# A change to a kernel

A Trainium2 kernel in raw Bass. Each change is traced through the code before it is run; then its result is given, and at the end why.

## The inputs

From the reference program:

~~~python
kernel_name = 'mk_decoder_postln_d1_seqx_r4_f1ebf5'
~~~

The reference program's inputs, by name, type and shape:

~~~text
x: float32 [16, 256, 512]
ctx_2048: float32 [16, 256, 512]
L0_attn_Wq: float32 [512, 512]
L0_attn_Wk: float32 [512, 128]
L0_attn_Wv: float32 [512, 128]
L0_attn_Wo: float32 [512, 512]
L0_xattn_Wi: float32 [1536, 16]
L0_xattn_bi: float32 [16]
L0_xattn_Wf: float32 [1536, 16]
L0_xattn_bf: float32 [16]
L0_xattn_ln_scale: float32 [512]
L0_ffn_router_w: float32 [16, 512]
L0_ffn_router_bias: float32 [16]
L0_ffn_Wu: float32 [16, 512, 256]
L0_ffn_Wg: float32 [16, 512, 256]
L0_ffn_Wd: float32 [16, 256, 512]
L0_ffn_Su: float32 [1, 512, 512]
L0_ffn_Sg: float32 [1, 512, 512]
L0_ffn_Sd: float32 [1, 512, 512]
~~~

## The kernel

This version passes the check below. Parts that the changes do not touch are left out, as marked.

~~~python
import math
from contextlib import ExitStack
import numpy as np
import concourse.bass as bass
from concourse import mybir
F32 = mybir.dt.float32
F32R = mybir.dt.float32r
I32 = mybir.dt.int32
U32 = mybir.dt.uint32
ALU = mybir.AluOpType
ACT = mybir.ActivationFunctionType
AX = mybir.AxisListType
P = 128
B, S, D = 16, 256, 512
ST = S // P
KC = D // P
H, HD, KV = 16, 32, 4
GQ = H // KV
QKV = D + 2 * KV * HD
QKH = H + KV
ROT = HD // 2
PAIRS = H // 2
HALF = H // 2
VA = HD + 1
# ... lines 25 to 33 left out
SCALE = 1.0 / math.sqrt(HD)
# ... lines 35 to 39 left out
        self.sem, self.per = sem, per
    def at(self, b, n):
        return b * self.per + n
def wait(eng, signal, b, n, rest=None):
    value = signal.at(b, n)
    if isinstance(value, int) and value == 0:
        return
    if rest is not None and not isinstance(value, int):
        register, met = rest
        eng.reg_mov(register, value)
        eng.wait_ge(met, 1)
        value = register
    eng.wait_ge(signal.sem, value)
# ... lines 53 to 55 left out
    def __call__(self, ins, rest=None):
# ... lines 57 to 61 left out
def bcast(ap, shape):
    return ap.unsqueeze(len(ap.shape)).to_broadcast(shape)
def decoder_layer(nc, x, xT, ctx_in, ctxT, wqkv, wo, gate_w, gate_b, ln_scale, router_w, router_b,
                  expert_ug, expert_d, su, sg, sd,
                  rope_cos, rope_sin, ident, mask, before, iota, out):
    x2_dram = nc.dram_tensor("x2_rows", [N, D], F32).ap()
    base_dram = nc.dram_tensor("base_rows", [N, D], F32).ap()
    xs_dram = nc.dram_tensor("sorted_rows", [MT * P, D], F32).ap()
    ys_dram = nc.dram_tensor("expert_rows", [MT * P, D], F32).ap()
# ... lines 71 to 81 left out
def attention_and_mlstm(nc, x, xT, ctx_in, ctxT, wqkv, wo, gate_w, gate_b, ln_scale, router_w, router_b,
                        su, sg, sd, rope_cos, rope_sin, ident, mask,
                        x2_dram, base_dram, xs_dram, logits, choice):
    with ExitStack() as ctx:
        def sb(name, shape, dt=F32):
            return ctx.enter_context(nc.sbuf_tensor(name, shape, dt))
        def sig(name, per):
            return Signal(ctx.enter_context(nc.semaphore(name)), per)
        wqkv_sb = sb("wqkv_sb", [P, KC, QKV])
        wo_sb = sb("wo_sb", [P, KC, D])
        su_sb = sb("su_sb", [P, KC, SF])
        sg_sb = sb("sg_sb", [P, KC, SF])
        sd_sb = sb("sd_sb", [P, SC, D])
        rw_sb = sb("rw_sb", [P, KC, E])
        rb_sb = sb("rb_sb", [P, E])
        lns_sb = sb("lns_sb", [P, D])
        cos_sb = sb("cos_sb", [P, ST, ROT])
        sin_sb = sb("sin_sb", [P, ST, 2, ROT // 2])
        id_sb = sb("id_sb", [P, P])
        idr_sb = sb("idr_sb", [P, P], F32R)
        mask_sb = sb("mask_sb", [P, P])
        maskr_sb = sb("maskr_sb", [P, P], F32R)
        gb_sb = sb("gb_sb", [48, 1])
        gw_raw = sb("gw_raw", [P, 3 * KC, 2, H])
        gw_hi = sb("gw_hi", [P, 2 * KC, P], F32R)
        gw_lo = sb("gw_lo", [P, 2 * KC, P], F32R)
        ones_row = sb("ones_row", [H, S])
        eps_half = sb("eps_half", [P, 2 * H])
        xT_sb = sb("xT_sb", [P, KC, S])
        x_sb = sb("x_sb", [P, ST, D])
# ... lines 112 to 118 stand in the diff
        k_stack = sb("k_stack", [98, KV, S], F32R)
        smax = sb("smax", [P, H, ST])
# ... lines 121 to 127 stand in the diff
        rstd1 = sb("rstd1", [P, ST])
        x1T_hi, x1T_lo = qkT_hi[:, 0:KC, :], qkT_lo[:, 0:KC, :]
        ctxT_sb = sb("ctxT_sb", [P, KC, S])
        ctxT_hi = sb("ctxT_hi", [P, KC, S], F32R)
        ctxT_lo = sb("ctxT_lo", [P, KC, S], F32R)
        ctx_sb = sb("ctx_sb", [P, ST, H, VA])
        mq_stack = sb("mq_stack", [100, H, S], F32R)
        mk_stack = sb("mk_stack", [100, H, S], F32R)
        spare = probs[:, :, :, :, :].rearrange("p a b t s -> p (a b t) s")
        g_tmp = spare[0:H, 0:3, :]
        g_cumf, g_in, g_max, g_log = (spare[0:H, k, :] for k in range(3, 7))
        gates = spare[0:48, 7, :]
        g_hi = sb("g_hi", [H, S], F32R)
        g_lo = sb("g_lo", [H, S], F32R)
        gm_hi = sb("gm_hi", [H, S], F32R)
        gm_lo = sb("gm_lo", [H, S], F32R)
        floor = sb("floor", [P, ST, H])
        decay = sb("decay", [P, 2, 384])
        weighted = sb("weighted", [P, 3, 384])
# ... lines 147 to 154 stand in the diff
        mv2 = sb("mv2", [P, ST, 2])
# ... lines 156 to 162 stand in the diff
        tanh_sb = sb("tanh_sb", [P, S])
        silu_sb = sb("silu_sb", [P, S])
        hT = sb("hT", [P, SC, S])
        gw_f = hT[:, :, :].rearrange("p c (a n) -> p (c a) n", n=P)
        ps = ctx.enter_context(nc.psum_tensor("ps", [P, 8, 512], F32))
        w_in = sig("w_in", 16 * 16)
        fill_out = sig("fill_out", 16)
        consts = sig("consts", 1)
        fills = sig("fills", 1)
        gsum = sig("gsum", 1)
        gwhi = sig("gwhi", 1)
        gwlo = sig("gwlo", 1)
        pro = sig("pro", 1)
        xT_in, x_in, ctxT_in, ctx_row_in = sig("xT_in", 16), sig("x_in", 16), sig("ctxT_in", 16), sig("ctx_row_in", 32)
        qkv_ready = sig("qkv_ready", ST)
        pass_done = sig("pass_done", ST)
        rope_step = sig("rope_step", ST)
        rope_done = sig("rope_done", ST)
        qkT_ready = sig("qkT_ready", 2)
        qk_hi_done, qk_lo_done = sig("qk_hi_done", 2), sig("qk_lo_done", 2)
        q_in, k_in = sig("q_in", 12 * 16), sig("k_in", 12 * 16)
        s_ready, smax_done = sig("s_ready", H), sig("smax_done", H)
# ... lines 185 to 192 stand in the diff
        x1T_ready, x1T_hi_done, x1T_lo_done = sig("x1T_ready", 1), sig("x1T_hi_done", 1), sig("x1T_lo_done", 1)
        ctx_hi_done, ctx_lo_done = sig("ctx_hi_done", 1), sig("ctx_lo_done", 1)
        mk_in = sig("mk_in", 12 * 16)
        mq_in = sig("mq_in", 12 * 16)
        gates_ready, gates_done = sig("gates_ready", 1), sig("gates_done", 1)
        gabs_done, gexp_done, gln_done = sig("gabs_done", 1), sig("gexp_done", 1), sig("gln_done", 1)
        g_step, g_rows, row_in = sig("g_step", 6), sig("g_rows", 1), sig("row_in", 64)
        glog_ready, floor_done = sig("glog_ready", 1), sig("floor_done", 1)
        qk2_ready, decay_ready = sig("qk2_ready", H), sig("decay_ready", H)
        decay_done, weighted_done = sig("decay_done", H), sig("weighted_done", H)
        av2_head = sig("av2_head", H)
        mrden_step, mh_done = sig("mrden_step", 8), sig("mh_done", 2)
        hmean_step, hmean_done = sig("hmean_step", 1), sig("hmean_done", 1)
        hsub_done, hsq_done = sig("hsub_done", 1), sig("hsq_done", 1)
        hvar_step, hvar_done = sig("hvar_step", 1), sig("hvar_done", 1)
        hrstd_done, y_step, y_done = sig("hrstd_done", 1), sig("y_step", 2), sig("y_done", 1)
# ... lines 209 to 216 left out
        ctx_v = ctx_in.rearrange("(b t p) (h d) -> b t p h d", t=ST, p=P, d=HD)
# ... lines 218 to 234 left out
        def _(sp):
            loads = [(wqkv_sb[:, :, :], wqkv), (wo_sb[:, :, :], wo), (su_sb[:, :, :], su), (sg_sb[:, :, :], sg),
                     (sd_sb[:, :, :], sd), (rw_sb[:, :, :], router_w), (rb_sb[:, :], router_b.partition_broadcast(P)),
                     (lns_sb[:, :], ln_scale.partition_broadcast(P)), (cos_sb[:, :, :], rope_cos),
                     (sin_sb[:, :, :, :], rope_sin), (id_sb[:, :], ident), (mask_sb[:, :], mask),
# ... lines 240 to 244 left out
            def stack(dst, hi, lo, chunk, done, order):
                for row, part in enumerate(order):
                    src = hi if part == "hi" else lo
                    for j in range(GQ):
                        if chunk is None:
                            d, s = dst[32 * row:32 * row + 32, j::GQ, :], src[32 * j:32 * j + 32, 0:KC, :]
# ... lines 251 to 253 left out
            Q_ROWS, K_ROWS = ("hi", "hi", "lo"), ("hi", "lo", "hi")
            def body(b, y, more):
# ... lines 256 to 272 left out
                if b is not None:
# ... lines 274 to 277 left out
                    stack(k_stack, qkT_hi, qkT_lo, KC, k_in, K_ROWS)
                    wait(sp, m_hi_done, b, 1)
                    wait(sp, m_lo_done, b, 1)
                    for row, src in ((96, m_hi), (97, m_lo)):
                        sp.dma_start(q_stack[row:row + 1, :, :].bitcast(F32), src[:, :].bitcast(F32))\
                            .then_inc(m_in.sem, 16)
                    if y is not None:
                        wait(sp, decay_ready, y, H)
                    wait(sp, ctx_hi_done, b, 1)
                    wait(sp, ctx_lo_done, b, 1)
                    stack(mk_stack, ctxT_hi, ctxT_lo, None, mk_in, K_ROWS)
            run(sp, body)
        @block.gpsimd
        def _(pool):
            rest = (pool.alloc_register("rest"), consts.sem)
            nc.gpsimd.memset(gb_sb[:, :], 0.0).then_inc(consts.sem, 1)
# ... lines 294 to 300 stand in the diff
            xs_v = xs_dram.rearrange("(t p) d -> p t d", p=P)
            zero_rows = sq[:, 0, :, :].rearrange("p h d -> p (h d)").unsqueeze(1).to_broadcast([P, FILL, D])
            for t in range(0, MT, FILL):
                pool.dma_start(xs_v[:, t:t + FILL, :], zero_rows).then_inc(fill_out.sem, 16)
            pool.dma_start(x_sb[:, :, :], x_v[0]).then_inc(x_in.sem, 16)
            pool.dma_start(ctxT_sb[:, :, :], ctxT[0]).then_inc(ctxT_in.sem, 16)
            pool.wait_ge(pro.sem, 4)
            pool.wait_ge(w_in.sem, 15 * 16)
            for g in range(2):
                nc.gpsimd.tensor_copy(gw_f[:, 0:KC, 32 * g:32 * g + H], gw_raw[:, 0:KC, g, :]).then_inc(gsum.sem, 1)
                nc.gpsimd.tensor_tensor(gw_f[:, KC:2 * KC, 32 * g:32 * g + H], gw_raw[:, KC:2 * KC, g, :],
                                        gw_raw[:, 2 * KC:3 * KC, g, :], ALU.add).then_inc(gsum.sem, 1)
            def body(b, y, more):
                if b is not None:
                    wait(pool, ctxT_in, b, 16)
                    if y is not None:
# ... lines 317 to 327 left out
                    for t in range(ST):
                        pool.dma_start(ctx_sb[:, t, :, 0:HD], ctx_v[b, t] if isinstance(b, int) else
# ... lines 330 to 349 left out
                if y is not None:
                    wait(pool, base_done, y, ST, rest=rest)
                    pool.dma_start(one(base_v, y), base[:, :, :]).then_inc(base_out.sem, 16)
# ... lines 353 to 358 left out
            body(None, B - 1, False)
            pool.wait_ge(x2_out.sem, 16 * B)
            pool.wait_ge(base_out.sem, 16 * B)
        @block.scalar
        def _(act):
            act.wait_ge(w_in.sem, 15 * 16)
            nc.scalar.copy(idr_sb[:, :], id_sb[:, :]).then_inc(consts.sem, 1)
            nc.scalar.copy(maskr_sb[:, :], mask_sb[:, :]).then_inc(consts.sem, 1)
            act.wait_ge(gsum.sem, 4)
            nc.scalar.copy(gw_hi[:, :, :], gw_f[:, :, :]).then_inc(gwhi.sem, 1)
            act.wait_ge(pro.sem, 4)
            def body(b, y, more):
                def pass_through(t):
                    wait(act, qkv_ready, b, t + 1)
                    if t == 0:
                        wait(act, qkT_ready, b, 0)
# ... lines 375 to 381 stand in the diff
                    nc.scalar.activation(g_tmp[:, 1, :], g_tmp[:, 0, :], ACT.Exp).then_inc(gexp_done.sem, 1)
                    wait(act, gexp_done, y, 1)
                    nc.scalar.activation(g_tmp[:, 2, :], g_tmp[:, 1, :], ACT.Ln, bias=1.0).then_inc(gln_done.sem, 1)
                if b is not None:
                    pass_through(0)
                    pass_through(1)
                    wait(act, q_in, b, 0)
                    wait(act, k_in, b, 0)
                    if y is not None:
                        wait(act, mq_in, y, 12 * 16)
                    wait(act, qkT_ready, b, 1)
                    nc.scalar.copy(qkT_hi[:, 0:KC, :], ps[:, 6:8, :].rearrange("p a (c s) -> p (a c) s", s=S))\
                        .then_inc(qk_hi_done.sem, 1)
                    wait(act, qkT_ready, b, 2)
                    nc.scalar.copy(qkT_hi[:, KC, :], ps[:, 5, 0:S]).then_inc(qk_hi_done.sem, 1)
                if y is not None:
# ... lines 398 to 407 left out
                def exp_pair(i):
                    wait(act, t_ready, b, i + 1)
                    if i >= 2:
                        wait(act, av_pair, b, i - 1)
                    for j in range(2):
                        ins = nc.scalar.activation(probs[:, i % 2, j, :, :],
                                                   ps[:, 2 * (i % 2) + j, :].rearrange("p (t s) -> p t s", s=S),
                                                   ACT.Exp, scale=SCALE)
                    ins.then_inc(p_done.sem, 1)
                def tanh(c):
                    wait(act, ug_ready, y, c + 1)
                    wait(act, silu_done, y, c)
                    nc.scalar.activation(tanh_sb[:, :], ps[:, 6 + c % 2, 0:S], ACT.Tanh, scale=0.5).then_inc(tanh_done.sem, 1)
                if b is not None:
                    for i in range(PAIRS):
                        exp_pair(i)
                if y is not None:
                    wait(act, x2T_ready, y, 1)
                    wait(act, ug_ready, y, 0)
                    nc.scalar.copy(x2T[:, :, :], ps[:, 0:2, :].rearrange("p a (c s) -> p (a c) s", s=S)).then_inc(x2T_done.sem, 1)
# ... lines 428 to 436 stand in the diff
                        wait(act, mq_in, y, 12 * 16)
                    nc.scalar.copy(x1T_hi[:, :, :], ps[:, 4:6, :].rearrange("p a (c s) -> p (a c) s", s=S))\
                        .then_inc(x1T_hi_done.sem, 1)
            run(act, body)
        @block.vector
        def _(dve):
            rest = (dve.alloc_register("rest"), gwhi.sem)
            dve.wait_ge(gwhi.sem, 1)
            nc.vector.tensor_tensor(gw_lo[:, :, :], gw_f[:, :, :], gw_hi[:, :, :].bitcast(F32), ALU.subtract).then_inc(gwlo.sem, 1)
            nc.vector.memset(k_stack[96:98, :, :].bitcast(F32), -1.0).then_inc(gwlo.sem, 1)
            nc.vector.memset(mk_stack[96:100, :, :].bitcast(F32), -1.0).then_inc(gwlo.sem, 1)
            nc.vector.memset(mq_stack[96:100, :, :].bitcast(F32), 1.0).then_inc(gwlo.sem, 1)
            dve.wait_ge(pro.sem, 4)
            def body(b, y, more):
                def rope(t):
# ... lines 452 to 456 left out
                    qk = ps[:, 2 * t:2 * t + 2, :].rearrange("p a n -> p (a n)")[:, 0:QKH * HD].rearrange("p (h d) -> p h d", d=HD)
                    pr = qk[:, :, 0:ROT].rearrange("p h (i two) -> p h i two", two=2)
                    nc.vector.tensor_tensor(rope_a[:, :, :], qk[:, :, 0:ROT],
                                            cos_sb[:, t, :].unsqueeze(1).to_broadcast([P, QKH, ROT]), ALU.mult)
                    half = [P, QKH, ROT // 2]
                    nc.vector.tensor_tensor(rope_b[:, :, :, 0], pr[:, :, :, 1],
                                            sin_sb[:, t, 0, :].unsqueeze(1).to_broadcast(half), ALU.mult)
                    nc.vector.tensor_tensor(rope_b[:, :, :, 1], pr[:, :, :, 0],
                                            sin_sb[:, t, 1, :].unsqueeze(1).to_broadcast(half), ALU.mult).then_inc(rope_step.sem, 1)
# ... lines 466 to 469 left out
                if y is not None:
# ... lines 471 to 473 left out
                    nc.vector.scalar_tensor_tensor(g_tmp[:, 0, :], gates[32:48, :], -1.0, gates[32:48, :], ALU.mult, ALU.min).then_inc(gabs_done.sem, 1)
                if b is not None:
                    rope(0)
                if y is not None:
# ... lines 478 to 482 left out
                    step(nc.vector.tensor_tensor_scan(g_cumf, ones_row[:, :], g_in, 0.0, ALU.mult, ALU.add))
# ... lines 484 to 501 left out
                def normalise(half, step):
                    wait(dve, av2_head, y, HALF * (half + 1))
                    if half == 0:
                        wait(dve, floor_done, y, 1)
                        wait(dve, y_done, y, 0)
                    o = ps[:, 4:6, 0:HALF * VA].rearrange("p t (h c) -> p t h c", c=VA)
                    hs = slice(HALF * half, HALF * (half + 1))
                    step(nc.vector.scalar_tensor_tensor(mrden[:, :, :], o[:, :, :, HD], -1.0, floor[:, :, hs], ALU.mult, ALU.max))
                    step(nc.vector.tensor_tensor(mrden[:, :, :], o[:, :, :, HD], mrden[:, :, :], ALU.max))
                    step(nc.vector.tensor_scalar(mrden[:, :, :], mrden[:, :, :], ML_EPS, None, ALU.add))
                    step(nc.vector.reciprocal(mrden[:, :, :], mrden[:, :, :]))
                    for t in range(ST):
                        ins = nc.vector.tensor_tensor(hid[:, t, hs, :], o[:, t, :, 0:HD], bcast(mrden[:, t, :], [P, HALF, HD]), ALU.mult)
# ... lines 515 to 521 left out
                def maxima():
# ... lines 523 to 526 left out
                    nc.vector.tensor_tensor(m_lo[:, :], ps[0:H, 6, 0:S], m_hi[:, :].bitcast(F32), ALU.subtract).then_inc(m_lo_done.sem, 1)
                if y is not None:
                    step = Steps(dve, mrden_step, y)
                    for h in range(H):
# ... lines 531 to 534 left out
                        nc.vector.scalar_tensor_tensor(weighted[:, h % 3, :], ps[:, h % 2, 0:384], SCALE,
                                                       decay[:, h % 2, :], ALU.mult, ALU.mult).then_inc(weighted_done.sem, 1)
                        if h == HALF:
# ... lines 538 to 547 left out
                        max_head(k)
                    maxima()
                if y is not None:
                    hv = hid[:, :, :, :].rearrange("p t h d -> p (t h) d")
                    sv = sq[:, :, :, :].rearrange("p t h d -> p (t h) d")
                    wide = [P, ST * H, HD]
                    wait(dve, mh_done, y, 2)
                    nc.vector.tensor_reduce(hmean[:, :], hv, AX.X, ALU.add).then_inc(hmean_step.sem, 1)
                    wait(dve, hmean_step, y, 1)
                    nc.vector.tensor_scalar(hmean[:, :], hmean[:, :], 1.0 / HD, None, ALU.mult).then_inc(hmean_done.sem, 1)
                    wait(dve, hmean_done, y, 1)
                    nc.vector.tensor_tensor(hv, hv, bcast(hmean[:, :], wide), ALU.subtract).then_inc(hsub_done.sem, 1)
                    wait(dve, hsub_done, y, 1)
                    wait(dve, base_out, y, 0)
                    nc.vector.tensor_tensor(sv, hv, hv, ALU.mult).then_inc(hsq_done.sem, 1)
                    wait(dve, hsq_done, y, 1)
# ... lines 564 to 587 stand in the diff
                    step(nc.vector.tensor_tensor(hv, hv, bcast(hvar[:, :], wide), ALU.mult))
                    hf = hid[:, :, :, :].rearrange("p t h d -> p t (h d)")
                    step(nc.vector.tensor_tensor(hf, hf, lns_sb[:, :].unsqueeze(1).to_broadcast([P, ST, D]), ALU.mult))
                    step.end()
                    wait(dve, x2_out, y, 0)
                    nc.vector.tensor_tensor(x2[:, :, :], hf, x1[:, :, :], ALU.add).then_inc(y_done.sem, 1)
                if y is not None:
                    wait(dve, y_done, y, 1)
                    for t in range(ST):
                        nc.vector.bn_stats(stats2[:, t, :], x2[:, t, :]).then_inc(ln2_step.sem, 1)
# ... lines 598 to 609 stand in the diff
                    step = Steps(dve, top_step, y)
                    nc.vector.tensor_copy(logits[:, bass.ds(y * ST, ST), :], lg)
                    nc.vector.tensor_tensor(biased[:, :, :], lg, rb_sb[:, :].unsqueeze(1).to_broadcast([P, ST, E]), ALU.add)\
                        .then_inc(lg_done.sem, 1)
                    wait(dve, lg_done, y, 1, rest=rest)
                    for t in range(ST):
                        step(nc.vector.max(top8[:, t, :], biased[:, t, :]), rest=rest)
                        step(nc.vector.max_index(top8i[:, t, :], top8[:, t, :], biased[:, t, :]), rest=rest)
                    step(nc.vector.tensor_copy(choice[:, bass.ds(y * ST, ST), :], top8i[:, :, 0:TOPK]))
                    step.end()
                    for c in range(SC):
                        wait(dve, tanh_done, y, c + 1)
                        wait(dve, hT_done, y, c)
                        nc.vector.scalar_tensor_tensor(silu_sb[:, :], tanh_sb[:, :], 1.0, ps[:, 6 + c % 2, 0:S],
                                                       ALU.add, ALU.mult).then_inc(silu_done.sem, 1)
                        wait(dve, silu_done, y, c + 1)
                        if c == 0:
                            wait(dve, sd_ready, y, 0)
                        nc.vector.scalar_tensor_tensor(hT[:, c, :], silu_sb[:, :], 0.5, ps[:, 6 + c % 2, S:2 * S],
                                                       ALU.mult, ALU.mult).then_inc(hT_done.sem, 1)
# ... lines 630 to 639 stand in the diff
                        wait(dve, wo_ready, b, t + 1)
                        nc.vector.tensor_tensor(x1[:, t, :], ps[:, t, :], x_sb[:, t, :], ALU.add).then_inc(h_done.sem, 1)
                    for t in range(ST):
                        wait(dve, h_done, b, t + 1)
                        nc.vector.bn_stats(stats1[:, t, :], x1[:, t, :]).then_inc(ln1_step.sem, 1)
# ... lines 645 to 657 stand in the diff
            run(dve, body)
        @block.tensor
        def _(pe):
            rest = (pe.alloc_register("rest"), consts.sem)
            pe.wait_ge(w_in.sem, 15 * 16)
            pe.wait_ge(consts.sem, 3)
            pe.wait_ge(gwlo.sem, 4)
            def body(b, y, more):
                def qkv(t, parts=((0, 512), (512, QKV))):
                    for lo, hi in parts:
                        for c in range(KC):
                            ins = nc.tensor.matmul(ps[:, 2 * t + lo // 512, 0:hi - lo], xT_sb[:, c, P * t:P * t + P],
                                                   wqkv_sb[:, c, lo:hi], start=c == 0, stop=c == KC - 1)
                    if hi == QKV:
                        ins.then_inc(qkv_ready.sem, 1)
                if b is not None:
                    wait(pe, xT_in, b, 16)
                    wait(pe, h_done, b, 0)
                    qkv(0, ((0, 512),))
                if y is not None:
# ... lines 678 to 681 left out
                    for side, (hi, lo) in enumerate(((x1T_hi, x1T_lo), (ctxT_hi, ctxT_lo))):
                        for c in range(KC):
                            for w, v in ((gw_hi, hi), (gw_lo, hi), (gw_hi, lo)):
# ... lines 685 to 688 left out
                if b is not None:
                    qkv(0, ((512, QKV),))
                    if y is not None:
                        wait(pe, base_done, y, 0)
                    qkv(1)
# ... lines 694 to 698 left out
                    for c in range(KC):
                        for t in range(ST):
                            ins = nc.tensor.transpose(ps[:, 6 + c // 2, S * (c % 2) + P * t:S * (c % 2) + P * t + P],
                                                      qk_sb[:, t, GQ * c:GQ * c + GQ, :].rearrange("p h d -> p (h d)"), id_sb[:, :])
                    ins.then_inc(qkT_ready.sem, 1)
                    for t in range(ST):
                        ins = nc.tensor.transpose(ps[:, 5, P * t:P * t + P],
                                                  qk_sb[:, t, H:QKH, :].rearrange("p h d -> p (h d)"), id_sb[:, :])
                    ins.then_inc(qkT_ready.sem, 1)
                def decay_mm(h):
# ... lines 709 to 712 left out
                    bank = ps[:, 2 + h % 2, :]
                    for t, cols in ((0, slice(0, S)), (1, slice(S, 384))):
                        nc.tensor.matmul(bank[:, cols], mk_stack[96:100, h, P * t:P * t + P], mq_stack[96:100, h, P * t:S],
                                         start=True, stop=False)
                        ins = nc.tensor.matmul(bank[:, cols.start:cols.start + P], idr_sb[:, :], maskr_sb[:, :],
                                               start=False, stop=True)
                    ins.then_inc(decay_ready.sem, 1)
                def qk2_mm(h):
# ... lines 721 to 727 left out
                    for t, cols in ((0, slice(0, S)), (1, slice(S, 384))):
                        ins = nc.tensor.matmul(ps[:, h % 2, cols], mk_stack[0:96, h, P * t:P * t + P], mq_stack[0:96, h, P * t:S],
                                               start=True, stop=True)
                    ins.then_inc(qk2_ready.sem, 1)
                def av2(h):
# ... lines 733 to 738 left out
                    if h == HALF:
                        wait(pe, mh_done, y, 1)
                    col = VA * (h % HALF)
                    w = weighted[:, h % 3, :]
                    nc.tensor.matmul(ps[:, 4, col:col + VA], w[:, 0:P], ctx_sb[:, 0, h, :], start=True, stop=True)
                    nc.tensor.matmul(ps[:, 5, col:col + VA], w[:, P:S], ctx_sb[:, 0, h, :], start=True, stop=False)
                    nc.tensor.matmul(ps[:, 5, col:col + VA], w[:, S:384], ctx_sb[:, 1, h, :], start=False, stop=True)\
                        .then_inc(av2_head.sem, 1)
                def s_mm(k):
# ... lines 748 to 753 left out
                    for t in range(ST):
                        ins = nc.tensor.matmul(ps[:, 6 + k % 2, S * t:S * t + S], q_stack[0:96, k, P * t:P * t + P],
                                               k_stack[0:96, k // GQ, :], start=True, stop=True)
                    ins.then_inc(s_ready.sem, 1)
                def transpose_maxima():
                    wait(pe, smax_done, b, H)
                    for t in range(ST):
                        ins = nc.tensor.transpose(ps[0:H, 6, P * t:P * t + P], smax[:, :, t], id_sb[:, :])
                    ins.then_inc(m_ready.sem, 1)
                if y is not None:
                    wait(pe, g_rows, y, 1, rest=rest)
                    for t in range(ST):
                        ins = nc.tensor.transpose(ps[:, 4, S + H * t:S + H * t + H], g_log[:, P * t:P * t + P], id_sb[0:H, 0:H])
# ... lines 767 to 778 left out
                else:
                    for k in range(H):
                        s_mm(k)
                    transpose_maxima()
                def t_mm(i):
                    if i == 0:
                        wait(pe, m_in, b, 32)
                    if i >= 2:
                        wait(pe, p_done, b, i - 1)
                    for j in range(2):
                        for t in range(ST):
                            h = 2 * i + j
                            ins = nc.tensor.matmul(ps[:, 2 * (i % 2) + j, S * t:S * t + S], k_stack[0:98, h // GQ, P * t:P * t + P],
                                                   q_stack[0:98, h, :], start=True, stop=True)
                    ins.then_inc(t_ready.sem, 1)
                def av(i):
# ... lines 795 to 807 stand in the diff
                        wait(pe, hT_done, y, c - 1)
                    for w, lo in ((su_sb, 0), (sg_sb, S)):
                        for k in range(KC):
                            ins = nc.tensor.matmul(ps[:, 6 + c % 2, lo:lo + S], w[:, k, P * c:P * c + P], x2T[:, k, :],
                                                   start=k == 0, stop=k == KC - 1)
                    ins.then_inc(ug_ready.sem, 1)
                def down(t):
                    wait(pe, hT_done, y, SC)
                    for c in range(SC):
                        ins = nc.tensor.matmul(ps[:, 2 + t, :], hT[:, c, P * t:P * t + P], sd_sb[:, c, :],
                                               start=c == 0, stop=c == SC - 1)
                    ins.then_inc(sd_ready.sem, 1)
                if b is not None:
                    t_mm(0)
                    t_mm(1)
                    for i in range(PAIRS):
                        av(i)
                        if i + 2 < PAIRS:
                            t_mm(i + 2)
                if y is not None:
                    wait(pe, x2_done, y, ST)
                    if b is not None:
                        wait(pe, p_done, b, PAIRS)
                    for c in range(KC):
                        for t in range(ST):
                            ins = nc.tensor.transpose(ps[:, c // 2, S * (c % 2) + P * t:S * (c % 2) + P * t + P],
                                                      x2[:, t, P * c:P * c + P], id_sb[:, :])
# ... lines 835 to 841 stand in the diff
                                                   start=c == 0, stop=c == KC - 1)
                    ins.then_inc(lg_ready.sem, 1)
                    for c in range(SC):
                        if c == 1:
# ... lines 846 to 867 stand in the diff
                    for c in range(KC):
                        for t in range(ST):
                            ins = nc.tensor.transpose(ps[:, 4 + c // 2, S * (c % 2) + P * t:S * (c % 2) + P * t + P],
                                                      x1[:, t, P * c:P * c + P], id_sb[:, :])
                    ins.then_inc(x1T_ready.sem, 1)
            run(pe, body)
def experts(nc, expert_ug, expert_d, ident, before, iota, x2_dram, xs_dram, ys_dram, logits, choice, share, pos_i):
    W = 4
    with ExitStack() as ctx:
        def sb(name, shape, dt=F32):
            return ctx.enter_context(nc.sbuf_tensor(name, shape, dt))
        def sem(name):
            return ctx.enter_context(nc.semaphore(name))
        id_sb = sb("id2_sb", [P, P])
        before_sb = sb("before_sb", [P, P])
        ones_sb = sb("ones_sb", [P, P])
# ... lines 884 to 907 left out
        x2_all = sb("x2_all", [P, NT, D])
        ug_w = sb("ug_w", [P, W, KC, 2 * F])
        d_w = sb("d_w", [P, W, FC, D])
        rows = sb("rows", [P, W, D])
# ... lines 912 to 916 left out
        y_sb = sb("y_sb", [P, 2, D])
        ps = ctx.enter_context(nc.psum_tensor("ps2", [P, 8, 512], F32))
# ... lines 919 to 947 left out
        def _(sp):
            for dst, src in ((id_sb[:, :], ident), (before_sb[:, :], before), (iota_sb[:, :], iota)):
                sp.dma_start(dst, src).then_inc(const_in, 16)
            for q in range(4):
                part = slice(NT // 4 * q, NT // 4 * (q + 1))
# ... lines 953 to 993 left out
        def _(act):
# ... lines 995 to 1001 left out
            def copy_hidT(m, k):
# ... lines 1003 to 1005 left out
                nc.scalar.copy(hidT[:, k % 2, :, :], ps[:, 6 + k % 2, 0:FC * P].rearrange("p (f r) -> p f r", r=P))\
                    .then_inc(hidT_done, 1)
            def copy_rowsT(m, k):
# ... lines 1009 to 1011 left out
                nc.scalar.copy(rowsT[:, k % 2, :, :], ps[:, k % 2, :].rearrange("p (c r) -> p c r", r=P)).then_inc(rowsT_done, 1)
# ... lines 1013 to 1028 left out
        def _(dve):
# ... lines 1030 to 1038 left out
            for k in range(TOPK):
                step(v.tensor_tensor(onehot[:, k, :, :], bcast(choice[:, :, k], all3),
# ... lines 1041 to 1045 left out
            step(v.tensor_tensor_scan(run_f, ones_t[:, :], totals[:, :, :].rearrange("p e t -> p (e t)"), 0.0, ALU.mult, ALU.add))
# ... lines 1047 to 1051 left out
            step(v.tensor_tensor_scan(tiles_end[:, :], ones_t[:, 0:E], tiles_f[:, :], 0.0, ALU.mult, ALU.add))
            step(v.tensor_tensor(first_row[:, :], tiles_end[:, :], tiles_f[:, :], ALU.subtract))
            step(v.scalar_tensor_tensor(first_row[:, :], first_row[:, :], float(P), starts[:, :], ALU.mult, ALU.subtract))
            step(v.tensor_tensor(running[:, :, :], running[:, :, :], totals[:, :, :], ALU.subtract))
            step(v.tensor_tensor(running[:, :, :], running[:, :, :], bcast(first_row[:, :], [P, E, NT]), ALU.add))
            step(v.tensor_tensor(place[:, :, :], ps[:, 0, :].rearrange("p (t e) -> p t e", e=E),
                                 running[:, :, :].rearrange("p e t -> p t e"), ALU.add))
            for k in range(TOPK):
                step(v.tensor_tensor(product[:, :, :], onehot[:, k, :, :], place[:, :, :], ALU.mult))
# ... lines 1061 to 1063 left out
            step(v.tensor_tensor(passed[:, :, :], tiles_end[0:1, :].unsqueeze(1).to_broadcast(shape),
                                 bcast(iota_sb[0:1, :], shape), ALU.is_le))
# ... lines 1066 to 1071 left out
            for k in range(TOPK):
                step(v.tensor_tensor(product[:, :, :], onehot[:, k, :, :], logits[:, :, :], ALU.mult))
# ... lines 1074 to 1079 left out
            step(v.reciprocal(share_sum[:, :], share_sum[:, :]))
            for k in range(TOPK):
                v.tensor_tensor(share[:, k, :], share[:, k, :], share_sum[:, :], ALU.mult).then_inc(share_done, 1)
            def hidden(m, k):
                dve.wait_ge(tanh_done, m + 1)
                u, g = ps[:, 2 + k % 2, 0:F], ps[:, 2 + k % 2, F:2 * F]
                v.scalar_tensor_tensor(silu2[:, k % 2, :], tanh2[:, k % 2, :], 1.0, u, ALU.add, ALU.mult).then_inc(silu_done, 1)
# ... lines 1087 to 1089 left out
                v.scalar_tensor_tensor(hid2[:, k % 2, :], silu2[:, k % 2, :], 0.5, g, ALU.mult, ALU.mult).then_inc(hid_done, 1)
# ... lines 1091 to 1102 left out
        def _(pe):
# ... lines 1104 to 1110 left out
            def transpose_rows(m, k, landed):
# ... lines 1112 to 1114 left out
                for c in range(KC):
                    ins = nc.tensor.transpose(ps[:, k % 2, P * c:P * c + P], rows[:, k % W, P * c:P * c + P], id_sb[:, :])
# ... lines 1117 to 1130 left out
            def transpose_hidden(m, k):
# ... lines 1132 to 1134 left out
                for f in range(FC):
                    ins = nc.tensor.transpose(ps[:, 6 + k % 2, P * f:P * f + P], hid2[:, k % 2, P * f:P * f + P], id_sb[:, :])
                ins.then_inc(hidT_ready, 1)
            def down(m, k):
                slot = slot_of(m)
                pe.wait_ge(hidT_done, m + 1)
                if k >= 2:
                    pe.wait_ge(y_done, m)
                for f in range(FC):
                    ins = nc.tensor.matmul(ps[:, 4 + k % 2, :], hidT[:, k % 2, f, :],
                                           d_w[:, bass.ds(slot, 1), f, :].rearrange("p o d -> p (o d)"),
                                           start=f == 0, stop=f == FC - 1)
                ins.then_inc(down_ready, 1)
            def step(n, k, landed):
# ... lines 1149 to 1154 left out
                if has(n, 3):
                    down(n - 3, k - 3)
# ... lines 1157 to 1165 left out
def combine(nc, base_dram, ys_dram, share, pos_i, out):
    R = 4
    with ExitStack() as ctx:
        def sb(name, shape, dt=F32):
            return ctx.enter_context(nc.sbuf_tensor(name, shape, dt))
        def sem(name):
            return ctx.enter_context(nc.semaphore(name))
        base = sb("cbase", [P, R, D])
        picked = sb("cpicked", [P, R, TOPK, D])
        total = sb("ctotal", [P, R, D])
# ... lines 1176 to 1179 left out
        result = sb("cresult", [P, R, D])
# ... lines 1181 to 1197 left out
        def _(sp):
# ... lines 1199 to 1201 left out
            def tile(n, k, landed):
                if k >= R:
                    sp.wait_ge(added, n - R + 1)
                sp.dma_start(base[:, k % R, :], tile_of(base_v, n)).then_inc(base_in[k % R], 16)
# ... lines 1206 to 1231 left out
        def _(dve):
            v = nc.vector
            rest = (dve.alloc_register("rest2"), base_in[0])
            def finish(n, k, stored):
                s = k % R
                dve.wait_ge(dev_done, n + 1)
                v.reciprocal(rstd[:, s:s + 1], dev[:, s:s + 1]).then_inc(rstd_done, 1)
# ... lines 1239 to 1241 left out
                v.tensor_scalar(result[:, s, :], total[:, s, :], mv[:, s, 0:1], rstd[:, s:s + 1],
                                ALU.subtract, ALU.mult).then_inc(normed, 1)
            def share_of(n, k):
                return share[:, k, n:n + 1] if isinstance(n, int) else share[:, k, bass.ds(n, 1)]
            def tile(n, k, landed):
# ... lines 1247 to 1250 left out
                step(v.scalar_tensor_tensor(total[:, s, :], picked[:, s, 0, :], share_of(n, 0), base[:, s, :], ALU.mult, ALU.add))
                v.scalar_tensor_tensor(total[:, s, :], picked[:, s, 1, :], share_of(n, 1), total[:, s, :], ALU.mult, ALU.add)\
# ... lines 1253 to 1274 left out
def kernel(x, ctx_2048, L0_attn_Wq, L0_attn_Wk, L0_attn_Wv, L0_attn_Wo, L0_xattn_Wi, L0_xattn_bi, L0_xattn_Wf,
# ... lines 1276 to 1288 left out
    ins = {
        "x": x.reshape(N, D), "xT": columns(x), "ctx_in": ctx_2048.reshape(N, D), "ctxT": columns(ctx_2048),
# ... lines 1291 to 1307 left out
    args["out"] = nc.dram_tensor("out_rows", (B, S, D), F32, kind="ExternalOutput").ap()
# ... lines 1309 to 1311 left out
~~~

## The check

Each version is built for the chip and then run in the instruction-level simulator with its race detector on. The run must end, and the outputs must be finite and agree with the reference within bounds. A version can fail by a data race, a semaphore race, a deadlock, NaN or inf, wrong values, a read of memory that it has not written, or a refusal by the build. The simulator fills memory that was never written with NaN and refuses most reads of bytes that still belong to an earlier tile.

## Change 1, to the kernel above

~~~diff
--- before.py
+++ after.py
@@ -112,7 +112,7 @@
         qk_sb = sb("qk_sb", [P, ST, QKH, HD])
         rope_a = sb("rope_a", [P, QKH, ROT])
         rope_b = sb("rope_b", [P, QKH, ROT // 2, 2])
-        v_sb = sb("v_sb", [P, ST, KV, VA])
+        v_sb = sb("v_sb", [P, ST, KV, HD])
         qkT_hi = sb("qkT_hi", [P, KC + 1, S], F32R)
         qkT_lo = sb("qkT_lo", [P, KC + 1, S], F32R)
         q_stack = sb("q_stack", [98, H, S], F32R)
@@ -121,7 +121,8 @@
         m_hi = sb("m_hi", [H, S], F32R)
         m_lo = sb("m_lo", [H, S], F32R)
         probs = sb("probs", [P, 2, 2, ST, S])
-        arden = sb("arden", [P, ST, HALF])
+        arden = sb("arden", [P, S])
+        ones_k = sb("ones_k", [P, HD])
         x1 = sb("x1", [P, ST, D])
         stats1 = sb("stats1", [P, ST, 6])
         mv1 = sb("mv1", [P, ST, 2])
@@ -147,8 +148,9 @@
         mrden = sb("mrden", [P, ST, HALF])
         hid = sb("hid", [P, ST, H, HD])
         sq = sb("sq", [P, ST, H, HD])
-        att = sq[:, :, :, :].rearrange("p t h d -> p t (h d)")
-        base = att
+        sq_flat = sq[:, :, :, :].rearrange("p t h d -> p (t h d)")
+        attT = sq_flat.rearrange("p (c s) -> p c s", s=S)
+        base = sq_flat.rearrange("p (t d) -> p t d", d=D)
         hmean = sb("hmean", [P, ST * H])
         hvar = sb("hvar", [P, ST * H])
         stats2 = sb("stats2", [P, ST, 6])
@@ -156,7 +158,6 @@
         rstd2 = sb("rstd2", [P, ST])
         x2 = sb("x2", [P, ST, D])
         x2T = sb("x2T", [P, KC, S])
-        attT = x2T
         biased = sb("biased", [P, ST, E])
         top8 = sb("top8", [P, ST, 8])
         top8i = sb("top8i", [P, ST, 8], U32)
@@ -185,8 +186,7 @@
         m_ready, m_hi_done, m_lo_done, m_in = sig("m_ready", 1), sig("m_hi_done", 1), sig("m_lo_done", 1), sig("m_in", 32)
         t_ready, p_done = sig("t_ready", PAIRS), sig("p_done", PAIRS)
         av_pair = sig("av_pair", PAIRS)
-        arden_done, att_done = sig("arden_done", 2), sig("att_done", 2)
-        attT_ready, attT_done = sig("attT_ready", 1), sig("attT_done", 1)
+        arden_done, att_done = sig("arden_done", KC), sig("att_done", KC)
         wo_ready, h_done = sig("wo_ready", ST), sig("h_done", ST)
         ln1_step, mv1_done, rstd1_step, rstd1_done = sig("ln1_step", ST), sig("mv1_done", ST), sig("rstd1_step", 1), sig("rstd1_done", 1)
         x1_done = sig("x1_done", ST)
@@ -294,7 +294,7 @@
             nc.gpsimd.memset(gw_f[:, :, :], 0.0).then_inc(fills.sem, 1)
             nc.gpsimd.memset(ones_row[:, :], 1.0).then_inc(pro.sem, 1)
             nc.gpsimd.memset(eps_half[:, :], -0.5).then_inc(pro.sem, 1)
-            nc.gpsimd.memset(v_sb[:, :, :, :], 1.0).then_inc(pro.sem, 1)
+            nc.gpsimd.memset(ones_k[:, :], 1.0).then_inc(pro.sem, 1)
             nc.gpsimd.memset(ctx_sb[:, :, :, :], 1.0).then_inc(pro.sem, 1)
             nc.gpsimd.memset(sq[:, 0, :, :], 0.0).then_inc(fills.sem, 1)
             pool.wait_ge(fills.sem, 2)
@@ -375,7 +375,7 @@
                         wait(act, av_pair, b, 0)
                     qkv = ps[:, 2 * t:2 * t + 2, :].rearrange("p a n -> p (a n)")
                     nc.scalar.copy(qk_sb[:, t, :, ROT:], qkv[:, 0:QKH * HD].rearrange("p (h d) -> p h d", d=HD)[:, :, ROT:])
-                    nc.scalar.copy(v_sb[:, t, :, 0:HD], qkv[:, QKH * HD:QKV].rearrange("p (h d) -> p h d", d=HD))\
+                    nc.scalar.copy(v_sb[:, t, :, :], qkv[:, QKH * HD:QKV].rearrange("p (h d) -> p h d", d=HD))\
                         .then_inc(pass_done.sem, 1)
                 if y is not None:
                     wait(act, gabs_done, y, 1)
@@ -428,9 +428,6 @@
                     for c in range(SC):
                         tanh(c)
                 if b is not None:
-                    wait(act, attT_ready, b, 1)
-                    wait(act, wo_ready, b, 0)
-                    nc.scalar.copy(attT[:, :, :], ps[:, 4:6, :].rearrange("p a (c s) -> p (a c) s", s=S)).then_inc(attT_done.sem, 1)
                     wait(act, x1T_ready, b, 1)
                     if y is not None:
                         wait(act, gates_ready, y, 1)
@@ -564,24 +561,23 @@
                     nc.vector.tensor_reduce(hvar[:, :], sv, AX.X, ALU.add).then_inc(hvar_step.sem, 1)
                     wait(dve, hvar_step, y, 1)
                     nc.vector.tensor_scalar(hvar[:, :], hvar[:, :], 1.0 / HD, ML_EPS, ALU.mult, ALU.add).then_inc(hvar_done.sem, 1)
-                def average(half):
-                    wait(dve, av_pair, b, PAIRS // 2 * (half + 1))
-                    if half == 0:
-                        wait(dve, attT_ready, b, 0)
+                def average(c):
+                    wait(dve, av_pair, b, 2 * c + 2)
+                    if c == 0:
+                        wait(dve, wo_ready, b, 0)
                         if y is None:
                             dve.wait_ge(fill_out.sem, 16 * (MT // FILL))
-                    else:
-                        wait(dve, att_done, b, 1)
-                    o = ps[:, 4 + 2 * half:6 + 2 * half, 0:HALF * VA].rearrange("p t (h c) -> p t h c", c=VA)
-                    nc.vector.reciprocal(arden[:, :, :], o[:, :, :, HD]).then_inc(arden_done.sem, 1)
-                    wait(dve, arden_done, b, half + 1)
-                    for t in range(ST):
-                        ins = nc.vector.tensor_tensor(
-                            att[:, t, D // 2 * half:D // 2 * (half + 1)].rearrange("p (h d) -> p h d", d=HD),
-                            o[:, t, :, 0:HD], bcast(arden[:, t, :], [P, HALF, HD]), ALU.mult)
+                    wait(dve, att_done, b, c)
+                    cols = slice(S * (c % 2), S * (c % 2) + S)
+                    nc.vector.reciprocal(arden[:, :], ps[:, 6 + c // 2, cols]).then_inc(arden_done.sem, 1)
+                    wait(dve, arden_done, b, c + 1)
+                    for lo, sums in ((0, P // 2), (P // 2, 0)):
+                        ins = nc.vector.tensor_tensor(attT[lo:lo + P // 2, c, :], ps[lo:lo + P // 2, 4 + c // 2, cols],
+                                                      arden[sums:sums + P // 2, :], ALU.mult)
                     ins.then_inc(att_done.sem, 1)
                 if b is not None:
                     average(0)
+                    average(1)
                 if y is not None:
                     wait(dve, hrstd_done, y, 1)
                     step = Steps(dve, y_step, y)
@@ -598,12 +594,15 @@
                     for t in range(ST):
                         wait(dve, ln2_step, y, t + 1, rest=rest)
                         nc.vector.bn_aggr(mv2[:, t, :], stats2[:, t, :]).then_inc(mv2_done.sem, 1)
+                if b is not None:
+                    average(2)
+                if y is not None:
                     wait(dve, rstd2_done, y, 1)
                     for t in range(ST):
                         nc.vector.tensor_scalar(x2[:, t, :], x2[:, t, :], mv2[:, t, 0:1], rstd2[:, t:t + 1],
                                                 ALU.subtract, ALU.mult).then_inc(x2_done.sem, 1)
                 if b is not None:
-                    average(1)
+                    average(3)
                 if y is not None:
                     wait(dve, lg_ready, y, 1)
                     lg = ps[:, 7, 0:ST * E].rearrange("p (t e) -> p t e", e=E)
@@ -630,10 +629,8 @@
                 def add_base(t):
                     wait(dve, sd_ready, y, t + 1)
                     if t == 0 and b is not None:
-                        wait(dve, attT_ready, b, 1)
+                        wait(dve, wo_ready, b, ST)
                     nc.vector.tensor_tensor(base[:, t, :], ps[:, 2 + t, :], x2[:, t, :], ALU.add).then_inc(base_done.sem, 1)
-                if y is not None:
-                    add_base(0)
                 if b is not None:
                     wait(dve, x_in, b, 16)
                     for t in range(ST):
@@ -645,13 +642,15 @@
                     for t in range(ST):
                         wait(dve, ln1_step, b, t + 1, rest=rest)
                         nc.vector.bn_aggr(mv1[:, t, :], stats1[:, t, :]).then_inc(mv1_done.sem, 1)
-                if y is not None:
-                    add_base(1)
                 if b is not None:
                     wait(dve, rstd1_done, b, 1)
                     for t in range(ST):
                         nc.vector.tensor_scalar(x1[:, t, :], x1[:, t, :], mv1[:, t, 0:1], rstd1[:, t:t + 1],
                                                 ALU.subtract, ALU.mult).then_inc(x1_done.sem, 1)
+                if y is not None:
+                    add_base(0)
+                    add_base(1)
+                if b is not None:
                     wait(dve, x1T_hi_done, b, 1)
                     nc.vector.tensor_tensor(x1T_lo[:, :, :], ps[:, 4:6, :].rearrange("p a (c s) -> p (a c) s", s=S),
                                             x1T_hi[:, :, :].bitcast(F32), ALU.subtract).then_inc(x1T_lo_done.sem, 1)
@@ -795,13 +794,15 @@
                     wait(pe, p_done, b, i + 1)
                     if i == 0 and y is not None:
                         wait(pe, mh_done, y, 2)
-                    for j in range(2):
-                        h = 2 * i + j
-                        col = VA * (h % HALF)
-                        for s in range(ST):
-                            for t in range(ST):
-                                ins = nc.tensor.matmul(ps[:, 4 + 2 * (i // (PAIRS // 2)) + s, col:col + VA], probs[:, i % 2, j, t, P * s:P * s + P],
-                                                       v_sb[:, t, h // GQ, :], start=t == 0, stop=t == ST - 1)
+                    if i == 0:
+                        wait(pe, m_lo_done, b, 1)
+                    c, cols = i // 2, slice(S * (i // 2 % 2), S * (i // 2 % 2) + S)
+                    for t in range(ST):
+                        for weights, bank, lo in ((v_sb[:, t, c, :], 4 + c // 2, P // 2 * (i % 2)),
+                                                  (ones_k[:, :], 6 + c // 2, P // 2 * (1 - i % 2))):
+                            for j in range(2):
+                                ins = nc.tensor.matmul(ps[lo + HD * j:lo + HD * j + HD, bank, cols], weights,
+                                                       probs[:, i % 2, j, t, :], start=t == 0, stop=t == ST - 1)
                     ins.then_inc(av_pair.sem, 1)
                 def ug(c):
                     if c >= 2:
@@ -835,7 +836,7 @@
                     ins.then_inc(x2T_ready.sem, 1)
                     wait(pe, x2T_done, y, 1)
                     if b is not None:
-                        wait(pe, att_done, b, 2)
+                        wait(pe, att_done, b, KC)
                     for t in range(ST):
                         for c in range(KC):
                             ins = nc.tensor.matmul(ps[:, 7, E * t:E * t + E], x2T[:, c, P * t:P * t + P], rw_sb[:, c, :],
@@ -846,22 +847,14 @@
                             wait(pe, lg_done, y, 1)
                         ug(c)
                 if b is not None:
-                    wait(pe, att_done, b, 2)
-                    for c in range(KC):
-                        for t in range(ST):
-                            ins = nc.tensor.transpose(ps[:, 4 + c // 2, S * (c % 2) + P * t:S * (c % 2) + P * t + P],
-                                                      att[:, t, P * c:P * c + P], id_sb[:, :])
-                    ins.then_inc(attT_ready.sem, 1)
-                if y is not None:
-                    down(0)
-                if b is not None:
-                    wait(pe, attT_done, b, 1)
+                    wait(pe, att_done, b, KC)
                     for t in range(ST):
                         for c in range(KC):
                             ins = nc.tensor.matmul(ps[:, t, :], attT[:, c, P * t:P * t + P], wo_sb[:, c, :],
                                                    start=c == 0, stop=c == KC - 1)
                         ins.then_inc(wo_ready.sem, 1)
                 if y is not None:
+                    down(0)
                     down(1)
                 if b is not None:
                     wait(pe, x1_done, b, ST)
~~~

### Trace

1. The diff in order.
   - `v_sb` shrinks from VA=33 to HD=32 columns.
   - `arden` becomes [P, S], and `ones_k` [P, 32] is new.
   - `attT` becomes a view of `sq`, as `base` already was, and `attT` no longer aliases `x2T`.
   - `arden_done` and `att_done` count KC=4. `attT_ready` and `attT_done` vanish.
   - The pool memset moves from `v_sb` to `ones_k`, and the scalar copy fills all of `v_sb`.
   - The scalar attT copy goes.
   - `average` runs for c=0..3 on banks 4..7.
   - `add_base` moves after the x1 normalisation.
   - `av` writes 32-partition strips of banks 4+c//2 and 6+c//2.
   - The attT transposes go, and `down(0)` moves behind the output projection.

2. Views. `sq_flat` has 2*16*32 = 1024 elements per partition. `attT` is 4 x 256 and `base` is 2 x 512, so both fit. SBUF grows by 960 bytes for `arden` and 128 for `ones_k`, less 32 for `v_sb`. The growth is small and the total cannot be formed from the printed lines.

3. Is the new mapping right? `av(i)` has h = 2i+j and c = i//2, and h//GQ = i//2, so `v_sb[:, t, c, :]` is the correct key-value head.
   - For i=0 the values land on partitions 0-31 and 32-63 of bank 4, columns 0:256. The sums land on 64-127 of bank 6.
   - For i=1 the values land on 64-127 and the sums on 0-63.
   - For i=7, c=3: the values go to bank 5, partitions 64-127, columns 256:512, and the sums to bank 7, partitions 0-63.

   Partition 64*(i%2)+32j of chunk c is row 128c + 32*(h%4), which is what `wo_sb[:, c, :]` contracts. In `average`, lo=0 uses sums=64 and lo=64 uses sums=0, which matches the swap.

4. Accumulation. The t=0 matmuls for j=0,1 and for values and sums each open a group in its own bank and quadrant, and t=1 adds to it. The Trainium skill's PSUM page says a start clears bits for the bank on the written quadrants only. The start at c=1 clears bits of bank 4 whose c=0 sums are already complete, and the data stays. The values are right.

5. Operands. The outputs start at 0, 32, 64 or 96 with 32 partitions, which are legal column tiles. The contraction is a full 128 rows, so there is one row tile. The multiply in `average` reads PSUM at lo and SBUF `arden` at the other half. Only one tensor input is in PSUM and only one in SBUF, so the two-SBUF-input quadrant hang does not arise.

6. Is `ones_k` written before `av`? PE waits `gwlo` 4. The first of those increments follows `gwhi`, which follows `gsum` 4, which the pool issues after `pool.wait_ge(pro.sem, 4)`. The `ones_k` memset is one of those four increments.

7. `arden` reuse: `wait(dve, att_done, b, c)` precedes each reciprocal, and `arden_done` c+1 precedes the multiplies. Ordered.

8. `sq` reuse. The squares are reduced before `average(0)`: `hvar_step` is waited for. The earlier base store is covered by `wait(dve, base_out, y, 0)`, and the first trip by `fill_out`. `add_base(0)` overwrites attT only after `wo_ready` ST, which PE posts after its last read. For x2T, the scalar copy still waits on `ug_ready`, and attT no longer shares those bytes.

9. Deadlock? PE runs projection, down(0), down(1), then waits for `x1_done`. DVE runs h, x1, then add_base(0) and add_base(1) on `sd_ready`. Neither waits for a later item of the other. `average(2)`, before the x2 normalisation, needs `av_pair` 6, which PE posts before it waits on `x2_done`. No cycle in the printed lines.

10. Banks 6 and 7 entering `av`. Bank 6 held the maxima, and `wait(pe, m_lo_done, b, 1)` covers their reader. Bank 7's score reads end before `smax_done` H, which `transpose_maxima` waits for. Banks 4 and 5 are covered by `mh_done` 2. Later, the router writes bank 7 after `att_done` KC, and the x1 transposes into 4:6 also follow it.

11. Inside the loop, who orders `average` against the next `av`? `average(0)` starts at `av_pair` 2, that is after `av(0)` and `av(1)`. It reads columns 0:256 of bank 6 on all partitions, then of bank 4. PE meanwhile issues `t_mm(3)` and `av(2)`. For i=2, c=1: values go to bank 4, partitions 0-63, columns 256:512, and sums go to bank 6, partitions 64-127, the same columns.
    The waits of `av(2)` are `wait(pe, p_done, b, i + 1)` and the two guarded by i==0. None concerns `att_done` or `arden_done`. `exp_pair(2)` waits only on `t_ready` and `av_pair` 1, so no ordering comes through the scalar engine either.

12. Do disjoint columns excuse it? No byte is shared. The PSUM page, however, states that a TensorE write and a VectorE read in one bank and quadrant collide even at disjoint columns, and that a semaphore must guard by bank. `av(2)` and `av(3)` against `average(0)` meet exactly that. The pair recurs with c=3 against `average(2)` in banks 5 and 7.

13. Was this so before? The old `average(0)` read banks 4 and 5 while pairs 4..7 wrote banks 6 and 7, so the halves were separated by bank. The new split by `S * (c % 2)` puts neighbouring chunks in one bank.

14. Timing. `av(2)` follows one group of four score matmuls, while `average(0)` needs a reciprocal and two multiplies of 256 columns each from PSUM. With y present, DVE also reaches it only after the variance work, so PE may already be inside `av(2)` or `av(3)`. Overlap is likely on some trip.

15. Weighing. The arithmetic, the aliases, the startup order and the queues hold. The one fault found is the unordered PE write and DVE read of banks 4 and 6 (then 5 and 7) in the same quadrants. The forecast is a PSUM bank conflict, first at `average(0)` against `av(2)`. The remaining doubt is whether the detector judges by bank or by byte; by byte the version would pass.

Verdict before the run: it fails with a data race (chance of passing: 42 in 100).

### Result

The version failed with a data race.

~~~text
PsumBankConflict: PSUM bank conflict (core 0): DVE READ(ps) and the earlier PE WRITE(ps) both use PSUM bank 6, partitions 64-95, and nothing orders them: the earlier instruction is PE instruction #99 and engine DVE is only synchronized with PE instructions through #88.
Prior Instruction I-2549 :  PE Matmult out=[dt.float32@ps_set+265472:[[4096, 32], [1, 256]]] in=[dt.float32@probs_set+256:[[2048, 128], [1, 256]], dt.float32@ones_k_set:[[32, 128], [1, 32]]] start_tensor_calc=False stop_tensor_calc=True tile_size=(128, 32) tile_position=(0, 64) 
Current Instruction I-1171 : DVE Reciprocal wait:S[fill_out]>=80 out=[dt.float32@arden_set:[[256, 128], [1, 256]]] in=[dt.float32@ps_set+3072:[[4096, 128], [1, 256]]]  update:S[arden_done]++1
~~~

## Trying a fix

Step 11 found it: DVE I-1171 is `average(0)`'s reciprocal on bank 6; PE I-2549 (#99) is `av(2)`'s sum at column 256, partitions 64-95, beyond synchronised #88. Neighbouring chunks need different banks, and each bank's return needs an `att_done` wait; banks 5 and 7 likewise.

~~~diff
--- before.py
+++ after.py
@@ -569,9 +569,9 @@
                             dve.wait_ge(fill_out.sem, 16 * (MT // FILL))
                     wait(dve, att_done, b, c)
-                    cols = slice(S * (c % 2), S * (c % 2) + S)
-                    nc.vector.reciprocal(arden[:, :], ps[:, 6 + c // 2, cols]).then_inc(arden_done.sem, 1)
+                    cols = slice(S * (c // 2), S * (c // 2) + S)
+                    nc.vector.reciprocal(arden[:, :], ps[:, 6 + c % 2, cols]).then_inc(arden_done.sem, 1)
                     wait(dve, arden_done, b, c + 1)
                     for lo, sums in ((0, P // 2), (P // 2, 0)):
-                        ins = nc.vector.tensor_tensor(attT[lo:lo + P // 2, c, :], ps[lo:lo + P // 2, 4 + c // 2, cols],
+                        ins = nc.vector.tensor_tensor(attT[lo:lo + P // 2, c, :], ps[lo:lo + P // 2, 4 + c % 2, cols],
                                                       arden[sums:sums + P // 2, :], ALU.mult)
                     ins.then_inc(att_done.sem, 1)
@@ -797,8 +797,10 @@
                     if i == 0:
                         wait(pe, m_lo_done, b, 1)
-                    c, cols = i // 2, slice(S * (i // 2 % 2), S * (i // 2 % 2) + S)
-                    for t in range(ST):
-                        for weights, bank, lo in ((v_sb[:, t, c, :], 4 + c // 2, P // 2 * (i % 2)),
-                                                  (ones_k[:, :], 6 + c // 2, P // 2 * (1 - i % 2))):
+                    c, cols = i // 2, slice(S * (i // 4), S * (i // 4) + S)
+                    if i % 2 == 0 and c >= 2:
+                        wait(pe, att_done, b, c - 1, rest=rest)
+                    for t in range(ST):
+                        for weights, bank, lo in ((v_sb[:, t, c, :], 4 + c % 2, P // 2 * (i % 2)),
+                                                  (ones_k[:, :], 6 + c % 2, P // 2 * (1 - i % 2))):
                             for j in range(2):
                                 ins = nc.tensor.matmul(ps[lo + HD * j:lo + HD * j + HD, bank, cols], weights,
~~~

Chunks 0 and 2 use banks 4 and 6, chunks 1 and 3 banks 5 and 7. `av(4)` waits for `att_done` 1 and `av(6)` for 2. Their averages need only `av_pair` 2 and 4, posted earlier, so no cycle appears. The router and x1 transposes still follow `att_done` KC. The new waits reuse the `rest` register. A hidden fault in the moved base additions or in left-out lines remains possible; passing is likely. Chance of passing: 84 in 100.

The patched version passed the check.

The run confirms that separate banks and the `att_done` waits together remove the conflict, though not either part alone; the patched version was not run on a chip. The patch cures the fault. Products of chunks 2 and 3 no longer overlap `average(0)` and `average(1)` respectively. "Their averages need only `av_pair` 2 and 4" is too narrow: `average(0)` also waits on `wo_ready` and, when `y is None`, on `fill_out`. "Neighbouring chunks need different banks" is stricter than the rule: in the old layout, a wait by PE for `att_done` c before the first product of each chunk c from 1 on would order the same accesses, with less overlap.

## Why change 1 failed

The deciding rule, in the message and on the Trainium skill's PSUM page, is bank and quadrant: disjoint columns do not excuse an unordered write and read. The old kernel read banks 4 and 5 while pairs 4 to 7 wrote 6 and 7. On a chip, harm would come wherever the accesses overlap: `PSUM_COLLISION`, status 1004, and wrong read data. How often they overlap was not measured.

The trace in hindsight. Steps 11 and 12 decided it and hold: they name the missing wait and the bank shared by disjoint columns. Step 13's account of the old separation by halves also holds.

Step 15's doubt, bank or byte, is settled: the detector judges a PE write against a DVE read in PSUM by bank and quadrant, not by byte. Step 14's timing guess was not needed, since the report rests on missing order and comes on the first trip, before any `y` work. Step 10 leaned on left-out lines for the readers that post `smax_done`, and step 9 covered printed lines only; the check of the patched version reports no fault there.

To carry over. When a consumer is split into finer chunks that start before the producer has finished, list the PSUM bank and quadrant of each chunk and of the matmuls issued meanwhile. Disjoint columns of one bank and quadrant still need an order between the write and the read, here a wait by PE on the reader; different banks, or different quadrants of one bank, need none.
